# A change to a kernel

A Trainium2 kernel in Tile for eight cores. Each change is traced through the code before it is run; then its result is given, and at the end why.

## The inputs

From the reference program:

~~~python
kernel_name = 'mk_flamingo_gated_d2_seqx_r8_b66513'
~~~

The reference program's inputs, by name, type and shape, before any split over the cores:

~~~text
x: bfloat16 [4, 256, 512]
ctx_4096: bfloat16 [4, 64, 512]
g_xattn: bfloat16 [2]
g_ffn: bfloat16 [2]
L0_xattn_Wq: bfloat16 [512, 4096]
L0_xattn_bq: bfloat16 [4096]
L0_xattn_Wkv: bfloat16 [512, 2048]
L0_xattn_bkv: bfloat16 [2048]
L0_xattn_Wo: bfloat16 [4096, 512]
L0_xattn_bo: bfloat16 [512]
L0_ffn_w_gate_up: bfloat16 [2752, 512]
L0_ffn_w_down: bfloat16 [512, 1376]
L1_xattn_Wq: bfloat16 [512, 4096]
L1_xattn_Wk: bfloat16 [512, 1024]
L1_xattn_Wv: bfloat16 [512, 1024]
L1_xattn_Wo: bfloat16 [4096, 512]
L1_xattn_q_norm_w: bfloat16 [128]
L1_xattn_k_norm_w: bfloat16 [128]
L1_ffn_base_W: bfloat16 [512, 512]
L1_ffn_gate_W: bfloat16 [28, 512]
L1_ffn_lora_A: bfloat16 [28, 8, 512]
L1_ffn_lora_B: bfloat16 [28, 512, 8]
~~~

## The kernel

This version passes the check below.

~~~python
import math
from contextlib import ExitStack
from concourse import bass, mybir
from concourse.libnrt import (
    PhysicalAddress,
    get_dma_mask_from_physical,
    logical_to_physical_core_id,
)
from concourse.masks import make_identity
F32 = mybir.dt.float32
BF = mybir.dt.bfloat16
AF = mybir.ActivationFunctionType
OP = mybir.AluOpType
AX = mybir.AxisListType
PAIRS = ("core_a", "core_b")
ISQ = 128.0 ** -0.5
def input_shard_spec():
    return {
        "x": (PAIRS, None, None),
        "ctx_4096": (PAIRS, None, None),
        "L0_xattn_Wq": (None, "hbm"),
        "L0_xattn_bq": ("hbm",),
        "L0_xattn_Wo": ("hbm", None),
        "L1_xattn_Wq": (None, "hbm"),
        "L1_xattn_Wk": (None, "hbm"),
        "L1_xattn_Wv": (None, "hbm"),
        "L1_xattn_Wo": ("hbm", None),
    }
def _target(arm, rank):
    chip = arm.logical - arm.logical % 8
    dst = logical_to_physical_core_id(
        (chip + rank) % 128, arm.node_id_4, trn_type="TRN2"
    )
    mask = get_dma_mask_from_physical(arm.pa.phys, dst)
    return PhysicalAddress.from_phys(dst), mask
def kernel(tc, ins, outs):
    nc = tc.nc
    out = outs[0][:]
    ins = {k: v[:] for k, v in ins.items()}
    pid = nc.partition_id()
    par = pid % 2
    POOL = mybir.EngineType.Pool
    ET = mybir.EngineType
    with ExitStack() as es:
        cp = es.enter_context(tc.tile_pool(name="const", bufs=1))
        wp = es.enter_context(tc.tile_pool(name="wts", bufs=1))
        ap = es.enter_context(tc.tile_pool(name="acts", bufs=1))
        tp = es.enter_context(tc.tile_pool(name="tmp", bufs=3))
        pt = es.enter_context(
            tc.tile_pool(name="pt", bufs=1, space=bass.MemoryType.PSUM)
        )
        pa = es.enter_context(
            tc.tile_pool(name="pa", bufs=1, space=bass.MemoryType.PSUM)
        )
        ps_scope = ExitStack()
        ps = ps_scope.enter_context(
            tc.tile_pool(name="ps", bufs=4, space=bass.MemoryType.PSUM)
        )
        es.enter_context(tc.manual_schedule(engines={ET.PE, ET.Activation, ET.DVE, ET.Pool, ET.SP}))
        dve, act, pool, pe = nc.vector, nc.scalar, nc.gpsimd, nc.tensor
        def psum():
            return ps.tile([128, 512], F32, tag="s", name="ps_s")
        turn = {"t": 0, "a": 0}
        def bank(pool_, kind, which, shape, dt):
            if which is None:
                which = turn[kind]
                turn[kind] ^= 1
            return pool_.tile(shape, dt, tag=f"{kind}{which}", name=f"ps_{kind}{which}")
        def pst(n=1024, which=None, dt=BF):
            return bank(pt, "t", which, [128, n], dt)
        def acc(which=None):
            return bank(pa, "a", which, [128, 512], F32)
        def copy(eng, dst, src):
            return eng.copy(dst, src) if eng is act else eng.tensor_copy(dst, src)
        ld, ld2, ld3 = nc.sync.dma_start, nc.scalar.dma_start, nc.gpsimd.dma_start
        x_own = ap.tile([128, 512], BF, name="x_own")
        x_oth = ap.tile([128, 512], BF, name="x_oth")
        ctx = ap.tile([128, 512], BF, name="ctx")
        xin = ins["x"]
        ld2(out=x_oth[:], in_=xin[0, bass.ds(128 - par * 128, 128), :])
        act.preload_act_table_set("natural_log_exp_and_others")
        ld(out=x_own[:], in_=xin[0, bass.ds(par * 128, 128), :])
        ld(out=ctx[0:64, :], in_=ins["ctx_4096"][0])
        ld(out=ctx[64:128, :], in_=ins["ctx_4096"][0])
        def kin(w):
            return w.rearrange("(k p) n -> p k n", p=128)
        wk0 = wp.tile([128, 4, 512], BF, tag="wC", name="wk0")
        wv0 = wp.tile([128, 4, 512], BF, tag="wD", name="wv0")
        wkv = kin(ins["L0_xattn_Wkv"])
        ld(out=wk0[:], in_=wkv[:, :, bass.ds(par * 512, 512)])
        ld(out=wv0[:], in_=wkv[:, :, bass.ds(par * 512 + 1024, 512)])
        rows = cp.tile([32, 128], BF, name="rows")
        rows2 = cp.tile([32, 128], BF, name="rows2")
        dve.memset(rows[:], 0.0)
        dve.memset(rows2[:], 0.0)
        wq0 = wp.tile([128, 4, 2048], BF, tag="wA", name="wq0")
        wq0_d = kin(ins["L0_xattn_Wq"])
        for c in range(4):
            ld(out=wq0[:, :, c * 512:(c + 1) * 512], in_=wq0_d[:, :, c * 512:(c + 1) * 512])
        wo0 = wp.tile([128, 16, 512], BF, tag="wB", name="wo0")
        wo0_d = kin(ins["L0_xattn_Wo"])
        for c in range(4):
            ld(out=wo0[:, c * 4:c * 4 + 4, :], in_=wo0_d[:, c * 4:c * 4 + 4, :])
        wg = wp.tile([128, 6, 512], BF, tag="wA2", name="wg")
        wu = wp.tile([128, 6, 512], BF, tag="wU", name="wu")
        gu_d = ins["L0_ffn_w_gate_up"]
        for w, o in ((wg, 0), (wu, 1376)):
            ld(out=w[:, 0:5, :], in_=gu_d[bass.ds(par * 688 + o, 640), :].rearrange("(c p) h -> p c h", p=128))
            ld(out=w[0:48, 5, :], in_=gu_d[bass.ds(par * 688 + (o + 640), 48), :])
        wdn = wp.tile([128, 4, 688], BF, name="wdn")
        ld(out=wdn[:], in_=ins["L0_ffn_w_down"][:, bass.ds(par * 688, 688)].rearrange("(c p) i -> p c i", p=128))
        wgT = [wp.tile([128, 4, 688], BF, name=f"wgT{i}") for i in range(2)]
        wuT = [wp.tile([128, 4, 688], BF, name=f"wuT{i}") for i in range(2)]
        wdT = [wp.tile([128, 6, 512], BF, name=f"wdT{i}") for i in range(2)]
        ident = cp.tile([128, 128], BF, name="ident")
        make_identity(nc, ident[:])
        eps5 = cp.tile([128, 1], F32, name="eps5")
        dve.memset(eps5[:], 1e-5)
        eps6 = cp.tile([128, 1], F32, name="eps6")
        dve.memset(eps6[:], 1e-6)
        lisq = cp.tile([128, 1], F32, name="lisq")
        dve.memset(lisq[:], -0.5 * math.log(128.0))
        ones = cp.tile([128, 1], BF, name="ones")
        dve.memset(ones[:], 1.0)
        ld3(out=rows[16:20, :], in_=ins["L0_xattn_bkv"].rearrange("(h d) -> h d", d=128)[bass.ds(par * 4, 4), :])
        ld3(out=rows[20:24, :], in_=ins["L0_xattn_bkv"].rearrange("(h d) -> h d", d=128)[bass.ds(par * 4 + 8, 4), :])
        ld3(out=rows[0:16, :], in_=ins["L0_xattn_bq"].rearrange("(h d) -> h d", d=128))
        gates = cp.tile([128, 4], BF, name="gates")
        ld3(out=gates[:, 0:2], in_=ins["g_xattn"][None, :].broadcast_to([128, 2]))
        ld3(out=gates[:, 2:4], in_=ins["g_ffn"][None, :].broadcast_to([128, 2]))
        bo = cp.tile([128, 512], BF, name="bo")
        ld3(out=bo[:], in_=ins["L0_xattn_bo"][None, :].broadcast_to([128, 512]))
        ld3(out=rows2[0:1, :], in_=ins["L1_xattn_q_norm_w"][None, :])
        ld3(out=rows2[1:2, :], in_=ins["L1_xattn_k_norm_w"][None, :])
        recv_a = ap.tile([128, 512], BF, name="recv_a")
        recv_x = ap.tile([128, 4, 128], BF, name="recv_x")
        recv_b = ap.tile([128, 512], BF, name="recv_b")
        recv_f = ap.tile([128, 8, 512], BF, name="recv_f")
        pool.memset(recv_f[:], 0.0)
        pool.memset(wdT[0][:, 5, :], 0.0)
        vz = ap.tile([128, 2, 512], BF, name="vz")
        pool.memset(vz[:], 0.0)
        wk1 = wp.tile([128, 4, 512], BF, tag="wC", name="wk1")
        wv1 = wp.tile([128, 4, 512], BF, tag="wD", name="wv1")
        wb = wp.tile([128, 4, 512], BF, name="wb")
        wq1 = wp.tile([128, 4, 2048], BF, tag="wB", name="wq1")
        wo1 = wp.tile([128, 16, 512], BF, tag="wA", name="wo1")
        la = wp.tile([112, 2, 512], BF, name="la")
        gw = wp.tile([28, 512], BF, name="gw")
        lbn = wp.tile([112, 128, 8], BF, tag="wU", name="lbn")
        lbp = wp.tile([112, 8, 128], BF, name="lbp")
        lb = wp.tile([112, 2, 512], BF, name="lb")
        def transpose4(dst, src, eng=dve):
            p = pst(512)
            for k in range(4):
                pe.transpose(p[:, k * 128:(k + 1) * 128], src[:, k * 128:(k + 1) * 128], ident[:])
            copy(eng, dst, p[:].rearrange("p (k t) -> p k t", k=4))
        def ln_stats(src, name):
            st = tp.tile([128, 6], F32, tag="bst", name="st_" + name)
            mv = tp.tile([128, 2], F32, tag="bmv", name="mv_" + name)
            rs = tp.tile([128, 1], F32, tag="brs", name="rs_" + name)
            dve.bn_stats(st[:], src)
            dve.bn_aggr(mv[:], st[:])
            act.activation(rs[:], mv[:, 1:2], AF.Ln, bias=eps5[:])
            act.activation(rs[:], rs[:], AF.Exp, scale=-0.5)
            return mv, rs
        def ln_apply(src, mv, rs, name):
            xl = tp.tile([128, 512], BF, tag="h", name="xl_" + name)
            dve.tensor_scalar(xl[:], src, mv[:, 0:1], rs[:], OP.subtract, OP.mult)
            return xl
        def layernorm(src, name):
            return ln_apply(src, *ln_stats(src, name), name)
        ctxT = ap.tile([128, 4, 128], BF, name="ctxT")
        xT = ap.tile([128, 4, 2, 128], BF, tag="xv", name="xT")
        s1 = ln_stats(x_oth[:], "x1")
        s0 = ln_stats(x_own[:], "x0")
        transpose4(ctxT[:], ctx)
        xl1 = ln_apply(x_oth[:], *s1, "x1")
        xl0 = ln_apply(x_own[:], *s0, "x0")
        transpose4(xT[:, :, 1, :], xl1)
        transpose4(xT[:, :, 0, :], xl0, act)
        bT_ps = pst(1024)
        pe.transpose(bT_ps[:, 0:32], rows[:], ident[0:32, 0:32])
        bT = cp.tile([128, 32], F32, name="bT")
        dve.tensor_copy(bT[:], bT_ps[:, 0:32])
        te = cp.tile([128, 4], F32, name="te")
        tg = cp.tile([128, 4], F32, name="tg")
        act.activation(te[:], gates[:], AF.Exp, scale=-2.0)
        dve.tensor_scalar(te[:], te[:], 1e30, 1.0, OP.min, OP.add)
        dve.reciprocal(te[:], te[:])
        dve.tensor_scalar(tg[:], te[:], 2.0, -1.0, OP.mult, OP.add)
        xb = ap.tile([128, 512], F32, name="xb")
        pool.tensor_scalar(xb[:], bo[:], tg[:, 0:1], None, OP.mult)
        pool.tensor_tensor(xb[:], xb[:], x_own[:], OP.add)
        kT0 = ap.tile([128, 4, 64], BF, name="kT0")
        vT0 = ap.tile([128, 4, 64], BF, name="vT0")
        for w, dst, bcol in ((wk0, kT0, 16), (wv0, vT0, 20)):
            p = acc()
            for h in range(4):
                for k in range(4):
                    pe.matmul(p[:, h * 64:(h + 1) * 64], w[:, k, h * 128:(h + 1) * 128],
                              ctxT[:, k, 0:64], start=k == 0, stop=k == 3)
            dve.tensor_tensor(
                dst[:], p[:, 0:256].rearrange("p (h t) -> p h t", h=4),
                bT[:, bcol:bcol + 4].unsqueeze(2).broadcast_to([128, 4, 64]), OP.add)
        qT0 = ap.tile([128, 16, 2, 128], BF, tag="q", name="qT0")
        vw = ap.tile([128, 8, 512], BF, tag="vo", name="vw")
        pT0 = ap.tile([128, 2, 8, 128], BF, tag="pk", name="pT0")
        def l0_q(t, eng):
            p = psum()
            for j in range(2):
                h = 2 * t + j
                for k in range(4):
                    pe.matmul(p[:, j * 256:(j + 1) * 256], wq0[:, k, h * 128:(h + 1) * 128],
                              xT[:, k, :, :], start=k == 0, stop=k == 3)
            for j in range(2):
                h = 2 * t + j
                src = p[:, j * 256:(j + 1) * 256].rearrange("p (b t) -> p b t", b=2)
                if eng is act:
                    act.activation(qT0[:, h, :, :], src, AF.Identity, bias=bT[:, h:h + 1])
                else:
                    dve.tensor_scalar(qT0[:, h, :, :], src, bT[:, h:h + 1], None, OP.add)
        def l0_vw(j, eng):
            p = psum()
            for i in range(2):
                pe.matmul(p[i * 64:(i + 1) * 64, :], vT0[:, j // 2, :], wo0[:, 2 * j + i, :], start=True, stop=True)
            copy(eng, vw[:, j, :], p[:])
        sc = {}
        def l0_s(blk, half):
            p = acc()
            for i in range(8):
                h = half * 8 + i
                pe.matmul(p[:, i * 64:(i + 1) * 64], qT0[:, h, blk, :], kT0[:, h // 4, :], start=True, stop=True)
            sc[blk, half] = p
        def l0_sa(blk, half):
            p3 = sc[blk, half][:].rearrange("p (h t) -> p h t", h=8)
            mx = tp.tile([128, 8], F32, tag="mx0", name="mx0")
            dve.tensor_reduce(mx[:], p3, AX.X, OP.max)
            sc[blk, half] = (p3, mx)
        def l0_se(blk, half):
            p3, mx = sc[blk, half]
            sb = tp.tile([128, 8, 64], F32, tag="f", name="sb0")
            dve.tensor_tensor(sb[:], p3, mx[:].unsqueeze(2).broadcast_to([128, 8, 64]), OP.subtract)
            e = tp.tile([128, 8, 64], BF, tag="e0", name="e0", bufs=2)
            act.activation(e[:], sb[:], AF.Exp, scale=ISQ)
            sc[blk, half] = e
        def l0_sb(blk, half):
            e = sc[blk, half]
            sm = tp.tile([128, 8], F32, tag="sm0", name="sm0")
            dve.tensor_reduce(sm[:], e[:], AX.X, OP.add)
            rc = tp.tile([128, 8], F32, tag="rc0", name="rc0")
            dve.reciprocal(rc[:], sm[:])
            pn = tp.tile([128, 8, 64], BF, tag="pn0", name="pn0", bufs=4)
            pool.tensor_tensor(pn[:], e[:], rc[:].unsqueeze(2).broadcast_to([128, 8, 64]), OP.mult)
            sc[blk, half] = pn
        def l0_sc(blk, half, eng):
            transpose4(pT0[:, blk, half * 4:half * 4 + 4, :], sc[blk, half][:].rearrange("p h t -> p (h t)"), eng)
        def l0_out(blk, last=True):
            p = acc()
            for j in range(8):
                pe.matmul(p[:], pT0[:, blk, j, :], vw[:, j, :], start=j == 0, stop=last and j == 7)
            return p
        for t, eng in enumerate((act, dve, act, dve)):
            l0_q(t, eng)
        l0_q(4, act)
        l0_s(1, 0)
        l0_s(0, 0)
        l0_sa(1, 0)
        l0_se(1, 0)
        l0_q(5, act)
        l0_sa(0, 0)
        l0_sb(1, 0)
        l0_q(6, act)
        l0_se(0, 0)
        l0_q(7, act)
        l0_sb(0, 0)
        with tc.collective(
            replica_groups=[list(range(8))],
            shared_outs=[recv_a[:], recv_x[:], recv_b[:], recv_f[:], wgT[1][:], wuT[1][:], wdT[1][:]],
            sems=7,
        ) as cc:
            def send_partner(dst, src, slot):
                for arm in tc.SwitchCoreId([POOL]):
                    pa_, mask = _target(arm, (arm.logical % 8) ^ 1)
                    cc.remote_dma(dst, src, remote_sem=cc.sems[slot], pid=pa_.pnc, routing_id=pa_.rid, dma_engine_mask=mask)
            def recv(dst, slot):
                cc.wait_inc(cc.sems[slot], 16, acquire=[dst])
            def warm(n):
                p = psum()
                for _ in range(n):
                    pe.matmul(p[:], ident[:], vw[:, 0, :], start=True, stop=True)
            def t_tile():
                return ps.tile([128, 1024], BF, tag="s", name="ps_tt")
            def gu_transpose(src, dst, c, eng):
                p = t_tile()
                for i, n in ((0, 128), (1, 128 if c < 4 else 48)):
                    for k in range(4):
                        pe.transpose(p[:, (i * 4 + k) * 128:(i * 4 + k) * 128 + n], src[0:n, c + i, k * 128:(k + 1) * 128], ident[0:n, 0:n])
                if c < 4:
                    copy(eng, dst[:, :, c * 128:(c + 2) * 128].rearrange("p k (i t) -> p k i t", t=128),
                         p[:].rearrange("p (i k t) -> p k i t", k=4, t=128))
                else:
                    copy(eng, dst[:, :, 512:640], p[:, 0:512].rearrange("p (k t) -> p k t", t=128))
                    copy(eng, dst[:, :, 640:688], p[:, 512:1024].rearrange("p (k t) -> p k t", t=128)[:, :, 0:48])
            def dn_transpose(c, eng):
                p = t_tile()
                for i, n in ((0, 128), (1, 128 if c < 4 else 48)):
                    for k in range(4):
                        o = (c + i) * 128
                        pe.transpose(p[0:n, (i * 4 + k) * 128:(i * 4 + k + 1) * 128], wdn[:, k, o:o + n], ident[:])
                if c < 4:
                    copy(eng, wdT[0][:, c:c + 2, :].rearrange("p c t -> p (c t)"), p[:])
                else:
                    copy(eng, wdT[0][:, 4, :], p[:, 0:512])
                    return copy(eng, wdT[0][0:48, 5, :], p[0:48, 512:1024])
            l0_vw(0, act)
            l0_vw(1, act)
            l0_s(1, 1)
            l0_s(0, 1)
            l0_vw(2, act)
            l0_sa(1, 1)
            l0_se(1, 1)
            l0_sc(1, 0, act)
            l0_vw(3, act)
            l0_sa(0, 1)
            l0_sb(1, 1)
            l0_vw(4, act)
            l0_vw(5, act)
            l0_se(0, 1)
            l0_sb(0, 1)
            gu_transpose(wg, wgT[0], 0, act)
            l0_vw(6, dve)
            l0_sc(1, 1, dve)
            l0_vw(7, act)
            gu_transpose(wg, wgT[0], 4, dve)
            gu_transpose(wg, wgT[0], 2, act)
            l0_sc(0, 0, dve)
            p1 = l0_out(1)
            snd_a = ap.tile([128, 512], BF, tag="snd", name="snd_a")
            act.copy(snd_a[:], p1[:])
            send_partner(recv_a[:], snd_a[:], 0)
            recv(recv_a[:], 0)
            send_partner(wgT[1][:], wgT[0][:], 4)
            recv(wgT[1][:], 4)
            l0_sc(0, 1, dve)
            p0 = l0_out(0, last=False)
            gu_transpose(wu, wuT[0], 0, act)
            pe.matmul(p0[:], ident[:], recv_a[:], start=False, stop=True)
            x2 = ap.tile([128, 512], F32, tag="r24", name="x2")
            dve.scalar_tensor_tensor(x2[:], p0[:], tg[:, 0:1], xb[:], OP.mult, OP.add)
            gu_transpose(wu, wuT[0], 2, act)
            s2 = ln_stats(x2[:], "x2")
            gu_transpose(wu, wuT[0], 4, dve)
            act.preload_act_table_set("silu_and_others")
            xl2 = ln_apply(x2[:], *s2, "x2")
            send_partner(wuT[1][:], wuT[0][:], 5)
            recv(wuT[1][:], 5)
            dn_transpose(0, act)
            dn_transpose(2, act)
            x2T = ap.tile([128, 4, 128], BF, tag="x24", name="x2T")
            transpose4(x2T[:], xl2)
            hT = ap.tile([128, 12, 128], BF, name="hT")
            def ffn0_g(half, c0, c1):
                pg, pu = psum(), psum()
                for w, p in ((wgT[half], pg), (wuT[half], pu)):
                    for c in range(c0, c1):
                        n = 128 if c < 5 else 48
                        for k in range(4):
                            pe.matmul(p[0:n, (c - c0) * 128:(c - c0 + 1) * 128], w[:, k, c * 128:c * 128 + n], x2T[:, k, :],
                                      start=k == 0, stop=k == 3)
                for a, b, n in ((c0, min(c1, 5), 128),) + (((5, 6, 48),) if c1 == 6 else ()):
                    sl = slice((a - c0) * 128, (b - c0) * 128)
                    sg = tp.tile([128, 512], F32, tag="f", name="sg")
                    act.activation(sg[0:n, sl], pg[0:n, sl], AF.Silu)
                    dve.tensor_tensor(hT[0:n, half * 6 + a:half * 6 + b, :].rearrange("p c t -> p (c t)"), sg[0:n, sl], pu[0:n, sl], OP.mult)
            wd_last = dn_transpose(4, dve)
            ffn0_g(0, 0, 3)
            send_partner(wdT[1][:], wdT[0][:], 6)
            recv(wdT[1][:], 6)
            for w, n in ((wk1, "L1_xattn_Wk"), (wv1, "L1_xattn_Wv")):
                for k in range(4):
                    w_ = ld(out=w[:, k, :], in_=kin(ins[n])[:, k, :])
                    if w is wk1 and k == 0:
                        tc.add_manual_dep(w_.ins, wd_last.ins.name,
                                          mybir.DependencyInfo(mybir.DependencyClass.Sync, mybir.DependencyReason.DATA),
                                          reason="the transposed FFN0 weights go first")
            for q in range(4):
                ld(out=lbn[q * 28:(q + 1) * 28, :, :], in_=ins["L1_ffn_lora_B"][:, q * 128:(q + 1) * 128, :])
            pool.tensor_copy(lbp[:], lbn[:].rearrange("e o r -> e r o"))
            for c in range(4):
                ld(out=wb[:, c, :], in_=ins["L1_ffn_base_W"].rearrange("(c p) d -> p c d", p=128)[:, c, :])
            wq1_d = kin(ins["L1_xattn_Wq"])
            for c in range(4):
                for k in range(4):
                    ld(out=wq1[:, k, c * 512:(c + 1) * 512], in_=wq1_d[:, k, c * 512:(c + 1) * 512])
            wo1_d = kin(ins["L1_xattn_Wo"])
            for c in range(16):
                ld(out=wo1[:, c, :], in_=wo1_d[:, c, :])
            for i in range(2):
                ld(out=la[:, i, :], in_=ins["L1_ffn_lora_A"].rearrange("e r d -> (e r) d")[i * 112:(i + 1) * 112, :])
            ld(out=gw[:], in_=ins["L1_ffn_gate_W"])
            for i in range(2):
                for q in range(4):
                    ld(out=lb[:, i, q * 128:(q + 1) * 128], in_=lbp[q * 28 + i * 14:q * 28 + i * 14 + 14, :, :])
            ffn0_g(0, 3, 6)
            ffn0_g(1, 0, 3)
            ffn0_g(1, 3, 6)
            act.preload_act_table_set("natural_log_exp_and_others")
            py = acc()
            for half in range(2):
                for c in range(6):
                    n = 128 if c < 5 else 48
                    pe.matmul(py[:], hT[0:n, half * 6 + c, :], wdT[half][0:n, c, :], start=half == 0 and c == 0, stop=half == 1 and c == 5)
            x3 = ap.tile([128, 512], F32, name="x3")
            dve.scalar_tensor_tensor(x3[:], py[:], tg[:, 2:3], x2[:], OP.mult, OP.add)
            b2 = pst(1024)
            pe.transpose(b2[:, 0:32], rows2[:], ident[0:32, 0:32])
            wqk = cp.tile([128, 1], F32, name="wqk")
            kT1 = ap.tile([128, 4, 384], BF, tag="pk", name="kT1")
            v1 = ap.tile([128, 2, 512], BF, tag="xv", name="v1")
            def kv_mm(srcT, which):
                pk, pv = psum(), psum()
                for p, w in ((pk, wk1), (pv, wv1)):
                    for k in range(4):
                        pe.matmul(p[:], srcT[:, k, :], w[:, k, :], start=k == 0, stop=k == 3)
                return pk, pv
            def kv_a(pkv, which):
                pk, pv = pkv
                ksq = tp.tile([128, 512], F32, tag="f", name="ksq")
                act.activation(ksq[:], pk[:], AF.Square)
                if which == 2:
                    act.copy(vz[0:64, 0, :], pv[0:64, :])
                    act.copy(vz[64:128, 1, :], pv[64:128, :])
                else:
                    act.copy(v1[:, which, :], pv[:])
                ss = tp.tile([128, 4], F32, tag="kss", name="kss")
                dve.tensor_reduce(ss[:], ksq[:].rearrange("p (h d) -> p h d", h=4), AX.X, OP.add)
                rk = tp.tile([128, 4], F32, tag="rk", name="rk")
                act.activation(rk[:], ss[:], AF.Ln, bias=eps6[:], scale=1.0 / 128)
                act.activation(rk[:], rk[:], AF.Exp, scale=-0.5)
                kn = tp.tile([128, 512], BF, tag="h", name="kn")
                dve.tensor_tensor(kn[:].rearrange("p (h d) -> p h d", h=4), pk[:].rearrange("p (h d) -> p h d", h=4),
                                  rk[:].unsqueeze(2).broadcast_to([128, 4, 128]), OP.mult)
                return kn
            def kv_b(kn, which):
                p = pst(512)
                for h in range(4):
                    pe.transpose(p[:, h * 128:(h + 1) * 128], kn[:, h * 128:(h + 1) * 128], ident[:])
                p3 = p[:].rearrange("p (h t) -> p h t", h=4)
                if which == 2:
                    dve.tensor_scalar(kT1[:, :, 0:64], p3[:, :, 0:64], wqk[:], None, OP.mult)
                    dve.tensor_scalar(kT1[:, :, 320:384], p3[:, :, 0:64], wqk[:], None, OP.mult)
                else:
                    o = 64 + which * 128
                    dve.tensor_scalar(kT1[:, :, o:o + 128], p3, wqk[:], None, OP.mult)
            wbT = wp.tile([128, 4, 4, 128], BF, name="wbT")
            laT = wp.tile([128, 4, 252], BF, name="laT")
            def wb_transpose(c, eng):
                p = t_tile()
                for i in range(2):
                    for k in range(4):
                        pe.transpose(p[:, (i * 4 + k) * 128:(i * 4 + k + 1) * 128], wb[:, c + i, k * 128:(k + 1) * 128], ident[:])
                copy(eng, wbT[:, :, c:c + 2, :].rearrange("p k i t -> p i k t"), p[:].rearrange("p (i k t) -> p i k t", i=2, k=4))
            def la_transpose(eng):
                p = pst(1024)
                for src, n, o in ((la[:, 0, :], 112, 0), (la[:, 1, :], 112, 112), (gw[:], 28, 224)):
                    for k in range(4):
                        pe.transpose(p[:, k * 252 + o:k * 252 + o + n], src[:, k * 128:(k + 1) * 128], ident[0:n, 0:n])
                act.activation(laT[:].rearrange("p k n -> p (k n)"), p[:, 0:1008], AF.Copy, scale=2.0)
            wb_transpose(0, act)
            pk = kv_mm(ctxT, 2)
            s3 = ln_stats(x3[:], "x3")
            xl3 = ln_apply(x3[:], *s3, "x3")
            x3T = ap.tile([128, 4, 128], BF, name="x3T")
            warm(2)
            transpose4(x3T[:], xl3)
            send_partner(recv_x[:], x3T[:], 1)
            b2s = cp.tile([128, 2], F32, name="b2s")
            dve.tensor_copy(b2s[:], b2[:, 0:2])
            dve.tensor_tensor(wqk[:], b2s[:, 0:1], b2s[:, 1:2], OP.mult)
            kn2 = kv_a(pk, 2)
            pk = kv_mm(x3T, 0)
            kn0 = kv_a(pk, 0)
            kv_b(kn2, 2)
            qT1 = ap.tile([128, 2, 16, 128], BF, tag="q", name="qT1")
            rq = ap.tile([128, 2, 16], F32, name="rq")
            sqs = {}
            def l1_q(blk, g, srcT, p=None):
                p = p or psum()
                for j in range(4):
                    h = g * 4 + j
                    for k in range(4):
                        pe.matmul(p[:, j * 128:(j + 1) * 128], wq1[:, k, h * 128:(h + 1) * 128], srcT[:, k, :],
                                  start=k == 0, stop=k == 3)
                dst = qT1[:, blk, g * 4:g * 4 + 4, :].rearrange("p h t -> p (h t)")
                copy((act, dve)[g % 2], dst, p[:])
                sq = tp.tile([128, 512], BF, tag="qsq", name="qsq", bufs=6)
                pool.tensor_tensor(sq[:], dst, dst, OP.mult)
                sqs[blk, g] = sq
            def l1_rq(blk, g0, g1, prs=None):
                prs = prs or pst(512, None, F32)
                for g in range(g0, g1):
                    for j in range(4):
                        o = (g - g0) * 4 + j
                        pe.matmul(prs[:, o:o + 1], sqs[blk, g][:, j * 128:(j + 1) * 128], ones[:], start=True, stop=True)
                r = rq[:, blk, g0 * 4:g1 * 4]
                act.activation(r, prs[:, 0:(g1 - g0) * 4], AF.Ln, bias=eps6[:], scale=1.0 / 128)
                act.activation(r, r, AF.Exp, bias=lisq[:], scale=-0.5)
            wb_transpose(2, act)
            l1_q(0, 0, x3T)
            l1_q(0, 1, x3T)
            kv_b(kn0, 0)
            recv(recv_x[:], 1)
            pk = kv_mm(recv_x, 1)
            kn1 = kv_a(pk, 1)
            l1_q(1, 0, recv_x)
            l1_q(1, 1, recv_x)
            kv_b(kn1, 1)
            oT1 = ap.tile([128, 2, 16, 128], BF, tag="vo", name="oT1")
            units = [(blk, g, jj) for blk in (1, 0) for g in range(4) for jj in range(2)]
            st = {}
            def at_a(u):
                blk, g, jj = units[u]
                h0 = g * 4 + jj * 2
                if u < 2:
                    p = [psum()[:, 0:320] for _ in range(2)]
                else:
                    p2 = ps2.tile([128, 2, 512], F32, tag="s2", name="ps_s2")
                    p = [p2[:, i, 0:320] for i in range(2)]
                m2 = tp.tile([128, 2], F32, tag="m2", name="m2")
                for i in range(2):
                    o = 64 if i == 0 else 0
                    pe.matmul(p[i], qT1[:, blk, h0 + i, :], kT1[:, g, o:o + 320], start=True, stop=True)
                if u < 2:
                    for i in range(2):
                        dve.tensor_reduce(m2[:, i:i + 1], p[i], AX.X, OP.max)
                else:
                    dve.tensor_reduce(m2[:], p2[:, :, 0:320], AX.X, OP.max)
                st[u] = [p, m2]
            def at_e(u):
                blk, g, jj = units[u]
                h0 = g * 4 + jj * 2
                p, m2 = st[u]
                pr = tp.tile([128, 2, 320], BF, tag="pr", name="pr", bufs=4)
                nb = tp.tile([128, 2], F32, tag="nb", name="nb")
                sm = tp.tile([128, 2], F32, tag="sm", name="sm")
                dve.scalar_tensor_tensor(nb[:], m2[:], -1.0, rq[:, blk, h0:h0 + 2], OP.mult, OP.mult)
                for i in range(2):
                    act.activation(pr[:, i, :], p[i], AF.Exp, bias=nb[:, i:i + 1],
                                   scale=rq[:, blk, h0 + i:h0 + i + 1], accum_out=sm[:, i:i + 1])
                st[u] = [pr, sm]
            def at_r(u):
                rc = tp.tile([128, 2], F32, tag="rc", name="rc")
                dve.reciprocal(rc[:], st[u][1][:])
                st[u].append(rc)
            def at_n(u):
                pr, _, rc = st[u]
                for i, eng in enumerate((pool if 1 < u < 14 else dve, dve)):
                    eng.tensor_scalar(pr[:, i, :], pr[:, i, :], rc[:, i:i + 1], None, OP.mult)
            def at_b(u):
                pr = st[u][0][:].rearrange("p i k -> p (i k)")
                p = pst(640, 0)
                for dcol, scol in ((0, 0), (128, 384), (256, 128), (384, 512), (512, 256)):
                    pe.transpose(p[:, dcol:dcol + 128], pr[:, scol:scol + 128], ident[:])
                pT = tp.tile([128, 640], BF, tag="pT", name="pT")
                dve.tensor_copy(pT[:], p[:, 0:640])
                st[u] = pT
            po = {}
            def at_c(u):
                blk, g, jj = units[u]
                pT = st.pop(u)
                if jj == 0:
                    po[blk, g] = acc(1) if g % 2 == 0 else pst(512, 1, F32)
                if u == n - 1:
                    po[blk, g] = acc(1)
                o = po[blk, g][:, jj * 256:(jj + 1) * 256]
                gs = slice(g * 128, (g + 1) * 128)
                pe.matmul(o, v1[:, 0, gs], pT[:, 0:256], start=True, stop=False, skip_group_check=True)
                pe.matmul(o, v1[:, 1, gs], pT[:, 256:512], start=False, stop=False, skip_group_check=True)
                for i in range(2):
                    pe.matmul(o[:, i * 128:(i + 1) * 128], vz[:, i, gs], pT[:, 512:640], start=False, stop=True,
                              skip_group_check=True)
                if u >= n - 2:
                    h0 = g * 4 + jj * 2
                    copy((act, dve)[jj], oT1[:, blk, h0:h0 + 2, :].rearrange("p h t -> p (h t)"), o)
                elif jj == 1:
                    act.copy(oT1[:, blk, g * 4:g * 4 + 4, :].rearrange("p h t -> p (h t)"), po[blk, g][:])
            outp = {}
            def at_d(u):
                blk, g, jj = units[u]
                if blk not in outp:
                    outp[blk] = acc(0)
                p = outp[blk]
                for h in range(g * 4 + jj * 2, g * 4 + jj * 2 + 2):
                    pe.matmul(p[:], oT1[:, blk, h, :], wo1[:, h, :], start=h == 0, stop=h == 15)
            snd_b = ap.tile([128, 512], BF, tag="snd", name="snd_b")
            n = len(units)
            l1_q(1, 2, recv_x, acc(0))
            l1_rq(1, 0, 1)
            at_a(0)
            at_e(0)
            at_a(1)
            at_e(1)
            l1_q(1, 3, recv_x, acc(1))
            l1_rq(1, 1, 2)
            at_r(0)
            at_n(0)
            l1_q(0, 2, x3T, acc(0))
            l1_q(0, 3, x3T, pst(512, 1, F32))
            ps_scope.close()
            ps2 = es.enter_context(tc.tile_pool(name="ps2", bufs=2, space=bass.MemoryType.PSUM))
            for u in range(n + 4):
                if u + 2 < n:
                    at_a(u + 2)
                if u + 1 < n:
                    at_r(u + 1)
                if u == 11:
                    act.copy(snd_b[:], outp[1][:])
                    send_partner(recv_b[:], snd_b[:], 2)
                    recv(recv_b[:], 2)
                if u + 2 < n:
                    at_e(u + 2)
                if u + 1 < n:
                    at_n(u + 1)
                for v in {10: (6, 7), 11: ()}.get(u, (u - 4,) if u >= 4 else ()):
                    if v == n - 2:
                        pe.matmul(outp[0][:], ident[:], recv_b[:], start=False, stop=False)
                    at_d(v)
                if 1 <= u <= n:
                    at_c(u - 1)
                if u < n:
                    at_b(u)
                if u == 0:
                    l1_rq(1, 2, 4, acc(0))
                if u == 2:
                    l1_rq(0, 0, 4, acc(0))
            q0 = outp[0]
            def warm4(n):
                p = acc()
                for _ in range(n):
                    pe.matmul(p[:], ident[:], wo1[:, 0, :], start=True, stop=True)
            x4 = ap.tile([128, 512], F32, tag="r24", name="x4")
            sx = tp.tile([128, 1], F32, tag="sx", name="sx")
            nmu = tp.tile([128, 1], F32, tag="nmu", name="nmu")
            dve.scalar_tensor_tensor(x4[:], q0[:], tg[:, 1:2], x3[:], OP.mult, OP.add, accum_out=sx[:])
            la_transpose(act)
            warm4(4)
            dve.tensor_scalar(nmu[:], sx[:], -1.0 / 512, None, OP.mult)
            xl4 = tp.tile([128, 512], BF, tag="h", name="xl4")
            dve.tensor_scalar(xl4[:], x4[:], nmu[:], None, OP.add)
            sv = tp.tile([128, 1], F32, tag="sv", name="sv")
            jk = tp.tile([128, 512], F32, tag="f", name="jk")
            act.activation(jk[:], x4[:], AF.Square, bias=nmu[:], accum_out=sv[:])
            rs4 = tp.tile([128, 1], F32, tag="rs4", name="rs4")
            act.activation(rs4[:], sv[:], AF.Ln, bias=eps5[:], scale=1.0 / 512)
            act.activation(rs4[:], rs4[:], AF.Exp, scale=-0.5)
            rh = tp.tile([128, 3], F32, tag="rh", name="rh")
            x4T = ap.tile([128, 4, 128], BF, tag="x24", name="x4T")
            transpose4(x4T[:], xl4)
            dve.tensor_scalar(rh[:, 0:1], rs4[:], 0.5, None, OP.mult)
            dve.tensor_scalar(rh[:, 1:2], rs4[:], -0.5, None, OP.mult)
            dve.tensor_scalar(rh[:, 2:3], rs4[:], tg[:, 3:4], None, OP.mult)
            warm4(2)
            pl, pf = acc(), pst(512, None, F32)
            for o, n in ((224, 28), (0, 224)):
                for k in range(4):
                    pe.matmul(pl[:, o:o + n], x4T[:, k, :], laT[:, k, o:o + n], start=k == 0, stop=k == 3)
            for k in range(4):
                pe.matmul(pf[:], x4T[:, k, :], wbT[:, k, :, :].rearrange("p c t -> p (c t)"), start=k == 0, stop=False)
            lg = pl[:, 224:252]
            m8 = tp.tile([128, 8], F32, tag="m8", name="m8")
            dve.max(m8[:], lg)
            nm = tp.tile([128, 1], F32, tag="nm", name="nm")
            dve.tensor_scalar(nm[:], m8[:, 0:1], rh[:, 1:2], None, OP.mult)
            ex = tp.tile([128, 28], F32, tag="ex", name="ex")
            act.activation(ex[:], lg, AF.Exp, bias=nm[:], scale=rh[:, 0:1])
            gm = tp.tile([128, 28], F32, tag="gm", name="gm")
            gs_ = tp.tile([128, 1], F32, tag="gs", name="gs")
            dve.scalar_tensor_tensor(gm[:], lg, m8[:, 1:2], ex[:], OP.is_ge, OP.mult, accum_out=gs_[:])
            gr = tp.tile([128, 1], F32, tag="gr", name="gr")
            dve.reciprocal(gr[:], gs_[:])
            hl = tp.tile([128, 28, 8], BF, tag="hl", name="hl")
            dve.scalar_tensor_tensor(hl[:], pl[:, 0:224].rearrange("p (e r) -> p e r", r=8), gr[:],
                                     gm[:].unsqueeze(2).broadcast_to([128, 28, 8]), OP.mult, OP.mult)
            hlT = tp.tile([112, 2, 128], BF, tag="hlT", name="hlT")
            warm4(2)
            p = pst(512)
            hl2 = hl[:].rearrange("p e r -> p (e r)")
            for i in range(2):
                pe.transpose(p[0:112, i * 128:(i + 1) * 128], hl2[:, i * 112:(i + 1) * 112], ident[:])
            dve.tensor_copy(hlT[:], p[0:112, 0:256].rearrange("p (i t) -> p i t", i=2))
            for i in range(2):
                pe.matmul(pf[:], hlT[:, i, :], lb[:, i, :], start=False, stop=i == 1)
            y = ap.tile([128, 512], BF, name="y")
            dve.scalar_tensor_tensor(y[:], pf[:], rh[:, 2:3], x4[:], OP.mult, OP.add)
            for arm in tc.SwitchCoreId([POOL]):
                me = arm.logical % 8
                if me == 0:
                    cc.wait_inc(cc.sems[3], 7 * 8, acquire=[recv_f[:]])
                else:
                    pa_, mask = _target(arm, 0)
                    engs = [e for e in range(16) if mask >> e & 1][:8]
                    cc.remote_dma(recv_f[:, me, :], y[:], remote_sem=cc.sems[3], pid=pa_.pnc, routing_id=pa_.rid,
                                  dma_engine_mask=sum(1 << e for e in engs))
            of = out.rearrange("b s d -> (b s) d").rearrange("(r p) d -> p r d", p=128)
            nc.scalar.dma_start(out=of[:, 0, :], in_=y[:])
            nc.sync.dma_start(out=of[:, 1:8, :], in_=recv_f[:, 1:8, :])
~~~

## The check

Each version is built for the chip and then run in the instruction-level simulator with its race detector on. The run must end, and the outputs must be finite and agree with the reference within bounds. A version can fail by a data race, a semaphore race, a deadlock, NaN or inf, wrong values, a read of memory that it has not written, or a refusal by the build. The simulator fills memory that was never written with NaN and refuses most reads of bytes that still belong to an earlier tile. Tile gives a tile its slot at its first write; tiles of one tag take their slots in the order in which the code first writes them, while other ready work may be reordered; a deadlock over slots is found when the kernel is built.

## Change 1, to the kernel above

~~~diff
--- before.py
+++ after.py
@@ -135,8 +135,9 @@
         recv_a = ap.tile([128, 512], BF, name="recv_a")
         recv_x = ap.tile([128, 4, 128], BF, name="recv_x")
         recv_b = ap.tile([128, 512], BF, name="recv_b")
-        recv_f = ap.tile([128, 8, 512], BF, name="recv_f")
-        pool.memset(recv_f[:], 0.0)
+        recv_f = [ap.tile([128, 8, 256], BF, name=f"recv_f{j}") for j in range(2)]
+        for j in range(2):
+            pool.memset(recv_f[j][:], 0.0)
         pool.memset(wdT[0][:, 5, :], 0.0)
         vz = ap.tile([128, 2, 512], BF, name="vz")
         pool.memset(vz[:], 0.0)
@@ -276,8 +277,8 @@
         l0_sb(0, 0)
         with tc.collective(
             replica_groups=[list(range(8))],
-            shared_outs=[recv_a[:], recv_x[:], recv_b[:], recv_f[:], wgT[1][:], wuT[1][:], wdT[1][:]],
-            sems=7,
+            shared_outs=[recv_a[:], recv_x[:], recv_b[:], recv_f[0][:], recv_f[1][:], wgT[1][:], wuT[1][:], wdT[1][:]],
+            sems=8,
         ) as cc:
             def send_partner(dst, src, slot):
                 for arm in tc.SwitchCoreId([POOL]):
@@ -386,6 +387,9 @@
                                           reason="the transposed FFN0 weights go first")
             for q in range(4):
                 ld(out=lbn[q * 28:(q + 1) * 28, :, :], in_=ins["L1_ffn_lora_B"][:, q * 128:(q + 1) * 128, :])
+            for i in range(2):
+                ld(out=la[:, i, :], in_=ins["L1_ffn_lora_A"].rearrange("e r d -> (e r) d")[i * 112:(i + 1) * 112, :])
+            ld(out=gw[:], in_=ins["L1_ffn_gate_W"])
             pool.tensor_copy(lbp[:], lbn[:].rearrange("e o r -> e r o"))
             for c in range(4):
                 ld(out=wb[:, c, :], in_=ins["L1_ffn_base_W"].rearrange("(c p) d -> p c d", p=128)[:, c, :])
@@ -396,9 +400,6 @@
             wo1_d = kin(ins["L1_xattn_Wo"])
             for c in range(16):
                 ld(out=wo1[:, c, :], in_=wo1_d[:, c, :])
-            for i in range(2):
-                ld(out=la[:, i, :], in_=ins["L1_ffn_lora_A"].rearrange("e r d -> (e r) d")[i * 112:(i + 1) * 112, :])
-            ld(out=gw[:], in_=ins["L1_ffn_gate_W"])
             for i in range(2):
                 for q in range(4):
                     ld(out=lb[:, i, q * 128:(q + 1) * 128], in_=lbp[q * 28 + i * 14:q * 28 + i * 14 + 14, :, :])
@@ -472,12 +473,12 @@
             s3 = ln_stats(x3[:], "x3")
             xl3 = ln_apply(x3[:], *s3, "x3")
             x3T = ap.tile([128, 4, 128], BF, name="x3T")
-            warm(2)
-            transpose4(x3T[:], xl3)
-            send_partner(recv_x[:], x3T[:], 1)
             b2s = cp.tile([128, 2], F32, name="b2s")
             dve.tensor_copy(b2s[:], b2[:, 0:2])
             dve.tensor_tensor(wqk[:], b2s[:, 0:1], b2s[:, 1:2], OP.mult)
+            la_transpose(act)
+            transpose4(x3T[:], xl3)
+            send_partner(recv_x[:], x3T[:], 1)
             kn2 = kv_a(pk, 2)
             pk = kv_mm(x3T, 0)
             kn0 = kv_a(pk, 0)
@@ -485,7 +486,7 @@
             qT1 = ap.tile([128, 2, 16, 128], BF, tag="q", name="qT1")
             rq = ap.tile([128, 2, 16], F32, name="rq")
             sqs = {}
-            def l1_q(blk, g, srcT, p=None):
+            def l1_q(blk, g, srcT, p=None, eng=None):
                 p = p or psum()
                 for j in range(4):
                     h = g * 4 + j
@@ -493,7 +494,7 @@
                         pe.matmul(p[:, j * 128:(j + 1) * 128], wq1[:, k, h * 128:(h + 1) * 128], srcT[:, k, :],
                                   start=k == 0, stop=k == 3)
                 dst = qT1[:, blk, g * 4:g * 4 + 4, :].rearrange("p h t -> p (h t)")
-                copy((act, dve)[g % 2], dst, p[:])
+                copy(eng or (act, dve)[g % 2], dst, p[:])
                 sq = tp.tile([128, 512], BF, tag="qsq", name="qsq", bufs=6)
                 pool.tensor_tensor(sq[:], dst, dst, OP.mult)
                 sqs[blk, g] = sq
@@ -559,7 +560,7 @@
                     eng.tensor_scalar(pr[:, i, :], pr[:, i, :], rc[:, i:i + 1], None, OP.mult)
             def at_b(u):
                 pr = st[u][0][:].rearrange("p i k -> p (i k)")
-                p = pst(640, 0)
+                p = pst(640, 0) if u < n - 2 else ps2.tile([128, 2048], BF, tag="s2", name="ps_t2")
                 for dcol, scol in ((0, 0), (128, 384), (256, 128), (384, 512), (512, 256)):
                     pe.transpose(p[:, dcol:dcol + 128], pr[:, scol:scol + 128], ident[:])
                 pT = tp.tile([128, 640], BF, tag="pT", name="pT")
@@ -598,53 +599,63 @@
             l1_q(1, 2, recv_x, acc(0))
             l1_rq(1, 0, 1)
             at_a(0)
+            l1_rq(1, 1, 2)
             at_e(0)
             at_a(1)
             at_e(1)
             l1_q(1, 3, recv_x, acc(1))
-            l1_rq(1, 1, 2)
             at_r(0)
             at_n(0)
             l1_q(0, 2, x3T, acc(0))
-            l1_q(0, 3, x3T, pst(512, 1, F32))
+            at_b(0)
             ps_scope.close()
             ps2 = es.enter_context(tc.tile_pool(name="ps2", bufs=2, space=bass.MemoryType.PSUM))
-            for u in range(n + 4):
+            for u in range(n - 1):
                 if u + 2 < n:
                     at_a(u + 2)
-                if u + 1 < n:
-                    at_r(u + 1)
+                at_r(u + 1)
                 if u == 11:
                     act.copy(snd_b[:], outp[1][:])
                     send_partner(recv_b[:], snd_b[:], 2)
                     recv(recv_b[:], 2)
+                    x3b = ap.tile([128, 512], F32, name="x3b")
                 if u + 2 < n:
                     at_e(u + 2)
-                if u + 1 < n:
-                    at_n(u + 1)
-                for v in {10: (6, 7), 11: ()}.get(u, (u - 4,) if u >= 4 else ()):
-                    if v == n - 2:
-                        pe.matmul(outp[0][:], ident[:], recv_b[:], start=False, stop=False)
-                    at_d(v)
-                if 1 <= u <= n:
+                at_n(u + 1)
+                if u >= 4 and u != 11:
+                    at_d(u - 4)
+                if u == 1:
+                    l1_q(0, 3, x3T, pst(512, 1, F32), act)
+                if u >= 1:
                     at_c(u - 1)
-                if u < n:
+                if u >= 1:
                     at_b(u)
+                if u == 10:
+                    at_d(7)
                 if u == 0:
                     l1_rq(1, 2, 4, acc(0))
                 if u == 2:
                     l1_rq(0, 0, 4, acc(0))
+            pool.tensor_scalar(x3b[:], recv_b[:], tg[:, 1:2], None, OP.mult)
+            pool.tensor_tensor(x3b[:], x3b[:], x3[:], OP.add)
+            at_d(n - 5)
+            at_b(n - 1)
+            at_c(n - 2)
+            at_d(n - 4)
+            at_c(n - 1)
+            at_d(n - 3)
+            at_d(n - 2)
+            at_d(n - 1)
             q0 = outp[0]
-            def warm4(n):
-                p = acc()
+            def warm4(n, b):
+                p = acc(b)
                 for _ in range(n):
                     pe.matmul(p[:], ident[:], wo1[:, 0, :], start=True, stop=True)
             x4 = ap.tile([128, 512], F32, tag="r24", name="x4")
             sx = tp.tile([128, 1], F32, tag="sx", name="sx")
             nmu = tp.tile([128, 1], F32, tag="nmu", name="nmu")
-            dve.scalar_tensor_tensor(x4[:], q0[:], tg[:, 1:2], x3[:], OP.mult, OP.add, accum_out=sx[:])
-            la_transpose(act)
-            warm4(4)
+            dve.scalar_tensor_tensor(x4[:], q0[:], tg[:, 1:2], x3b[:], OP.mult, OP.add, accum_out=sx[:])
+            warm4(5, 1)
             dve.tensor_scalar(nmu[:], sx[:], -1.0 / 512, None, OP.mult)
             xl4 = tp.tile([128, 512], BF, tag="h", name="xl4")
             dve.tensor_scalar(xl4[:], x4[:], nmu[:], None, OP.add)
@@ -660,13 +671,13 @@
             dve.tensor_scalar(rh[:, 0:1], rs4[:], 0.5, None, OP.mult)
             dve.tensor_scalar(rh[:, 1:2], rs4[:], -0.5, None, OP.mult)
             dve.tensor_scalar(rh[:, 2:3], rs4[:], tg[:, 3:4], None, OP.mult)
-            warm4(2)
-            pl, pf = acc(), pst(512, None, F32)
+            warm4(2, 1)
+            pl, pf = acc(0), pst(512, None, F32)
             for o, n in ((224, 28), (0, 224)):
                 for k in range(4):
                     pe.matmul(pl[:, o:o + n], x4T[:, k, :], laT[:, k, o:o + n], start=k == 0, stop=k == 3)
             for k in range(4):
-                pe.matmul(pf[:], x4T[:, k, :], wbT[:, k, :, :].rearrange("p c t -> p (c t)"), start=k == 0, stop=False)
+                pe.matmul(pf[:], x4T[:, k, :], wbT[:, k, :, :].rearrange("p c t -> p (c t)"), start=k == 0, stop=k == 3)
             lg = pl[:, 224:252]
             m8 = tp.tile([128, 8], F32, tag="m8", name="m8")
             dve.max(m8[:], lg)
@@ -677,31 +688,38 @@
             gm = tp.tile([128, 28], F32, tag="gm", name="gm")
             gs_ = tp.tile([128, 1], F32, tag="gs", name="gs")
             dve.scalar_tensor_tensor(gm[:], lg, m8[:, 1:2], ex[:], OP.is_ge, OP.mult, accum_out=gs_[:])
+            hl = tp.tile([128, 28, 8], BF, tag="hl", name="hl")
+            dve.tensor_tensor(hl[:], pl[:, 0:224].rearrange("p (e r) -> p e r", r=8),
+                              gm[:].unsqueeze(2).broadcast_to([128, 28, 8]), OP.mult)
+            hlT = tp.tile([112, 2, 128], BF, tag="hlT", name="hlT")
+            warm4(2, 1)
             gr = tp.tile([128, 1], F32, tag="gr", name="gr")
             dve.reciprocal(gr[:], gs_[:])
-            hl = tp.tile([128, 28, 8], BF, tag="hl", name="hl")
-            dve.scalar_tensor_tensor(hl[:], pl[:, 0:224].rearrange("p (e r) -> p e r", r=8), gr[:],
-                                     gm[:].unsqueeze(2).broadcast_to([128, 28, 8]), OP.mult, OP.mult)
-            hlT = tp.tile([112, 2, 128], BF, tag="hlT", name="hlT")
-            warm4(2)
+            dve.tensor_tensor(gr[:], gr[:], rh[:, 2:3], OP.mult)
             p = pst(512)
             hl2 = hl[:].rearrange("p e r -> p (e r)")
             for i in range(2):
                 pe.transpose(p[0:112, i * 128:(i + 1) * 128], hl2[:, i * 112:(i + 1) * 112], ident[:])
             dve.tensor_copy(hlT[:], p[0:112, 0:256].rearrange("p (i t) -> p i t", i=2))
-            for i in range(2):
-                pe.matmul(pf[:], hlT[:, i, :], lb[:, i, :], start=False, stop=i == 1)
-            y = ap.tile([128, 512], BF, name="y")
-            dve.scalar_tensor_tensor(y[:], pf[:], rh[:, 2:3], x4[:], OP.mult, OP.add)
-            for arm in tc.SwitchCoreId([POOL]):
-                me = arm.logical % 8
-                if me == 0:
-                    cc.wait_inc(cc.sems[3], 7 * 8, acquire=[recv_f[:]])
-                else:
-                    pa_, mask = _target(arm, 0)
-                    engs = [e for e in range(16) if mask >> e & 1][:8]
-                    cc.remote_dma(recv_f[:, me, :], y[:], remote_sem=cc.sems[3], pid=pa_.pnc, routing_id=pa_.rid,
-                                  dma_engine_mask=sum(1 << e for e in engs))
+            base = ap.tile([128, 512], F32, tag="snd", name="base")
+            dve.scalar_tensor_tensor(base[:], pf[:], rh[:, 2:3], x4[:], OP.mult, OP.add)
+            y = [ap.tile([128, 256], BF, name=f"y{j}") for j in range(2)]
+            for j in range(2):
+                p = ps2.tile([128, 2, 512], F32, tag="s2", name="ps_y")
+                for i in range(2):
+                    pe.matmul(p[:, 0, 0:256], hlT[:, i, :], lb[:, i, j * 256:(j + 1) * 256], start=i == 0, stop=i == 1)
+                dve.scalar_tensor_tensor(y[j][:], p[:, 0, 0:256], gr[:], base[:, j * 256:(j + 1) * 256], OP.mult, OP.add)
             of = out.rearrange("b s d -> (b s) d").rearrange("(r p) d -> p r d", p=128)
-            nc.scalar.dma_start(out=of[:, 0, :], in_=y[:])
-            nc.sync.dma_start(out=of[:, 1:8, :], in_=recv_f[:, 1:8, :])
+            for j in range(2):
+                for arm in tc.SwitchCoreId([POOL]):
+                    me = arm.logical % 8
+                    if me == 0:
+                        cc.wait_inc(cc.sems[(3, 7)[j]], 7 * 8, acquire=[recv_f[j][:]])
+                    else:
+                        pa_, mask = _target(arm, 0)
+                        engs = [e for e in range(16) if mask >> e & 1][:8]
+                        cc.remote_dma(recv_f[j][:, me, :], y[j][:], remote_sem=cc.sems[(3, 7)[j]], pid=pa_.pnc, routing_id=pa_.rid,
+                                      dma_engine_mask=sum(1 << e for e in engs))
+                sl = slice(j * 256, (j + 1) * 256)
+                nc.scalar.dma_start(out=of[:, 0, sl], in_=y[j][:])
+                nc.sync.dma_start(out=of[:, 1:8, sl], in_=recv_f[j][:, 1:8, :])
~~~

### Trace

1. The hunks, in order.
- `recv_f` becomes two tiles of [128, 8, 256] BF, each with a Pool memset.
- The collective gets eight `shared_outs` and `sems=8`.
- The loads of `la` and `gw` move up the SP queue, right after `lbn`.
- Before `send_partner(recv_x...)`: `warm(2)` is dropped, the `b2s`/`wqk` lines move up, and `la_transpose(act)` is inserted (tags t0/t1).
- `l1_q` gains `eng`.
- `at_b` for units 14 and 15 uses `ps2` tag s2.
- Prologue: `l1_rq(1, 1, 2)` moves earlier, `at_b(0)` moves in, `l1_q(0, 3)` moves to u==1.
- The loop runs `range(n - 1)` with a hand-written tail. `recv_b` leaves the PE and enters `x3b` on Pool.
- `warm4` takes a bank, `pl` is `acc(0)`, and `pf` closes at k==3.
- `hl` is unnormalised, `gr` includes `rh[:, 2:3]`, and `base` takes tag snd.
- `y`, the sends and the output stores are split into halves on sems 3 and 7.

2. Early `la_transpose`: are its inputs written? `ld(out=la[:, i, :]...` for both i and `ld(out=gw[:]...` now precede it in code. Ahead of them on SP are the wk1/wv1 loads (gated by `wd_last` and tags wC/wD) and lbn (tag wU, released by `gu_transpose(wu, wuT[0], 4, dve)`). All of those producers come earlier on PE, DVE and ACT, so PE waits on a load that can proceed. `laT` gets 4*252 = 1008 columns and the activation reads `p[:, 0:1008]`, all of them written. It lives until the last FFN.

3. Which t banks does this stretch use? `b2 = pst(1024)` takes one bank X, `la_transpose` takes the other, and `transpose4(x3T)` takes X again. X is free only after `dve.tensor_copy(b2s[:], b2[:, 0:2])`. Left in its old place, that read would still have come before the copy of x3T on DVE but after the transpose that needs X, which would be a cycle. The hunk moves it ahead of `la_transpose`, so X is released first. `wqk` is ready before `kv_b(kn2, 2)`. The dropped `warm(2)` only wrote a psum tile that nobody read, so no value goes with it.

4. Prologue. `l1_rq(1, 1, 2)` reads `sqs[1, 1]`, made by `l1_q(1, 1, recv_x)` earlier. `at_e(0)` needs `rq[:, 1, 0:2]`, written by `l1_rq(1, 0, 1)`. `at_b(0)` follows `at_n(0)`, so `st[0]` is the three-element list, and 0 < 14 selects tag t0, so `ps2` is not needed yet. `n = len(units)` is already 16.

5. Does qsq, with six buffers, block? The order is (0,0), (0,1), (1,0), (1,1), (1,2), (1,3), (0,2), (0,3). By the seventh, (1,0) and (1,1) have been read on PE by the two early `l1_rq` calls, so free slots exist. The eighth, at u==1, also has (1,2) and (1,3) freed at u==0. `l1_rq(0, 0, 4)` at u==2 finds `sqs[0, 3]` made at u==1.

6. Loop by hand.
- u=0: a(2), r(1), e(2), n(1), rq(1,2,4) on a0.
- u=1: a(3), r(2), e(3), n(2), `l1_q(0,3)` on t1, copied by ACT; c(0) on a1; b(1).
- u=2: a(4), c(1), b(2), rq(0,0,4) on a0. Then u=3: c(2) takes t1, already released by the ACT copy of u=1.
- u=10: d(6), c(9), b(10), d(7). Unit 7 holds h = 14, 15, so `outp[1]` stops there, and u=11 copies it to `snd_b`. c(7) ran at u=8.
- u=12: d(8) takes a0 after that copy; its oT1 data came from c(9) at u=10.
- u=14: r(15), n(15), d(10), c(13), b(14).
- Tail: d(11), b(15), c(14), d(12), c(15), d(13), d(14), d(15).

7. Is every unit used once and after its data? d covers 0..10 with 7 moved, then 11..15. d(12) needs the copy in c(13), at u=14. d(14) and d(15) follow c(14) and c(15), which copy their own halves because `u >= n - 2`. b(15) follows n(15) and precedes c(15). pr (4 buffers) and pT (3) hold at most three and two live tiles. Nothing is missed.

8. s2 slots. `ps2.tile([128, 2048], BF...)` is 4096 bytes, equal to [128, 2, 512] F32: two slots, four banks, with pt and pa two each, eight in all. b(14) replaces a(14), whose last reader is e(14) at u=12. b(15) replaces a(15), read by e(15) at u=13. The two `ps_y` tiles replace b(14) and b(15), freed by their `pT` copies. Transposes write columns 0 to 639 BF, 1280 bytes, inside one bank.

9. `recv_b` on Pool: `recv(recv_b[:], 2)` acquires it at u=11, before `pool.tensor_scalar(x3b[:], recv_b[:], ...)`. Operands are all SBUF, as GpSimd's lack of a PSUM port (PSUM page of the Trainium skill) requires. Algebra: q0*tg + (recv_b*tg + x3) equals the old (q0 + recv_b)*tg + x3. `x3b` is fully written before the in-place add, and Tile orders the two.

10. Tail banks. `warm4(5, 1)` takes a1 after c(15)'s DVE copy, and the later warms reuse a1. `pl = acc(0)` waits for `x4`, the reader of `q0`. `pl` stays in a0 while `warm4(2, 1)` uses a1. x4T, pf and hlT's `p` alternate on t, with `p` landing on the bank that x4T's copy freed, so `pf` is untouched until `base` reads it. In `pl`, the second group's start clears has_written bits of the first, already complete, whose data stays.

11. Values. Old: (pf + Σ hl·gr·lb)·rh2 + x4. New: base = pf·rh2 + x4, then p·(gr·rh2) + base. These are equal. `hl` differs only in where bf16 rounding falls; `ex` is at most 1, so nothing overflows. `hl` reads one PSUM tensor and one SBUF tensor; so do `base` and `y`.

12. Space, in bytes per partition, rounding small tiles to 32: wts 110432, acts 57472 (including x3b 2048 and snd 2048), tmp 33344 + 2784, const 2208. Total 206240, against about 208 KiB, leaving about 6,600. Growth is 3072. Coarser padding of the small tiles could erase this margin; the printed lines do not settle the granule.

13. snd reuse: `base` overwrites `snd_b` only after Tile releases it, a release that depends on its accessors, the remote read included.

14. Final exchange. Each half has its own semaphore, `cc.sems[(3, 7)[j]]`, valid with eight. Seven senders on eight engines give 56 = 7*8 each. Both `y` halves are computed before the first switch, so core 0's Pool wait for half 0 blocks no producer. `recv_f[j]` is memset before the collective and acquired before the SP store. Stores [128, 256] and [128, 7, 256] match their sources and cover disjoint columns. Could one half's increments satisfy the other's wait? The separate semaphores exclude that.

15. Weighing: no fault followed to a failure. The riskiest new access is `la_transpose` sitting between `b2` and x3T on two t banks; `dve.tensor_copy(b2s[:], b2[:, 0:2])`, moved ahead of it, closes that. What remains is SBUF padding and the builder's handling of the split collective. The forecast is a pass.

Verdict before the run: it passes the check (chance of passing: 86 in 100).

### Result

The version passed the check.

## Why change 1 passed

A near version deadlocked:

~~~text
concourse.bass_interp.DeadlockException: Deadlock detected!
Tile ps_t1_2969 (needed by I-2970, InstMatmult from kernel.py::157) is waiting for a slot of tag 't1' of pool 'pt' (bufs=1); all of that tag's slots are held by ps_t1_2918.
If the tiles on a line above must be live at the same time, raise bufs= for their tag or give some of them another tag.
Core 0, ins I-2971, InstMatmult from kernel.py::157 deadlocked waiting for instruction I-2970, InstMatmult from kernel.py::157 to start in instruction I-2971
Core 0, ins I-2972, InstMatmult from kernel.py::157 deadlocked waiting for instruction I-2971, InstMatmult from kernel.py::157 to start in instruction I-2972
[cut]
~~~

From that version to this one:

~~~diff
--- before.py
+++ after.py
@@ -474,10 +474,10 @@
             xl3 = ln_apply(x3[:], *s3, "x3")
             x3T = ap.tile([128, 4, 128], BF, name="x3T")
+            b2s = cp.tile([128, 2], F32, name="b2s")
+            dve.tensor_copy(b2s[:], b2[:, 0:2])
+            dve.tensor_tensor(wqk[:], b2s[:, 0:1], b2s[:, 1:2], OP.mult)
             la_transpose(act)
             transpose4(x3T[:], xl3)
             send_partner(recv_x[:], x3T[:], 1)
-            b2s = cp.tile([128, 2], F32, name="b2s")
-            dve.tensor_copy(b2s[:], b2[:, 0:2])
-            dve.tensor_tensor(wqk[:], b2s[:, 0:1], b2s[:, 1:2], OP.mult)
             kn2 = kv_a(pk, 2)
             pk = kv_mm(x3T, 0)
~~~

The likeliest place to break is tag `t1` of `pt`, which has one buffer. Counting the default `pst` turns, `b2 = pst(1024)` lands on t1, the inserted `la_transpose(act)` on t0 and `transpose4(x3T[:], xl3)` on t1 again. The x3T transposes therefore wait until b2's last reader, `dve.tensor_copy(b2s[:], b2[:, 0:2])`, has run. The passing version places that read before `la_transpose` and x3T's DVE copy.

The near version placed it after both. With DVE in `tc.manual_schedule`, the b2s copy sat behind x3T's copy. That copy waited for the transposes, and they waited for b2's slot: a cycle. The message reports `ps_t1_2969` waiting for t1, held by `ps_t1_2918`; line 157 of the message is the `pe.transpose` line of `transpose4`, so by the count above these are x3T's tile and b2.

The kernel before change 1 also read b2 late. There no `la_transpose` stood between, so x3T took t0 and the next t1 tile came in `kv_b(kn2, 2)`, after the read. The rule comes from the code (`bufs=1`, alternating tags, manual order) and the message. A deadlock over slots is found when the kernel is built, as the check says, so the near version got no results to compare.

On a chip. No chip run of this version is shown, and a pass in the simulator leaves that open.

The trace in hindsight. Step 3 decided it: b2 and x3T share a bank, and the b2s read must come first. Its account of the old order is false: "would still have come before the copy of x3T on DVE". `transpose4` copies on DVE by default, and the near version wrote the b2s copy after it. A read ahead of that copy would have freed the slot with no cycle.

Step 14's "core 0's Pool wait" is false: `cc.wait_inc` here executes nothing; the later SP read of `recv_f[j]` waits.

Step 12's totals recount to 206240, leaving about 6,600; the pass settles its doubt over padding. Step 13 holds: Tile releases `snd_b` only after all its accessors, and the simulator accepted the reuse.

To carry over. When a new tile is inserted into an alternating pair of one-buffer PSUM tags, recount which earlier tile each later one now replaces, and check that its last read precedes, in the manually scheduled engine order, anything that waits for the new tile.
